# A change to a kernel

A Trainium2 kernel in Tile for eight cores. Each change is traced through the code before it is run; then its result is given, and at the end why.

## The inputs

From the reference program:

~~~python
kernel_name = 'mk_adj_resnorm_d4_adj_r2_0f46ea'
~~~

The reference program's inputs, by name, type and shape, before any split over the cores:

~~~text
x: bfloat16 [32, 256, 128]
adj: bfloat16 [256, 256]
L0_gnn_bias_in: bfloat16 [256, 128]
L0_gnn_bias_out: bfloat16 [256, 128]
L0_gnn_gate_w_in: bfloat16 [128, 1]
L0_gnn_gate_b_in: bfloat16 [256, 1]
L0_gnn_gate_w_out: bfloat16 [128, 1]
L0_gnn_gate_b_out: bfloat16 [256, 1]
L0_gnn_loop_gate: bfloat16 [128, 1]
L1_gnn_W1: bfloat16 [256, 128]
L1_gnn_b1: bfloat16 [256]
L1_gnn_g1: bfloat16 [256]
L1_gnn_be1: bfloat16 [256]
L1_gnn_W2: bfloat16 [128, 256]
L1_gnn_b2: bfloat16 [128]
L1_gnn_g2: bfloat16 [128]
L1_gnn_be2: bfloat16 [128]
L2_gnn_W: bfloat16 [128, 128]
L2_gnn_a: bfloat16 [256, 1]
L3_gnn_Wg0: bfloat16 [128, 128]
L3_gnn_bg0: bfloat16 [128]
L3_gnn_Wg1: bfloat16 [128, 128]
L3_gnn_bg1: bfloat16 [128]
L3_gnn_Wih: bfloat16 [4, 512, 128]
L3_gnn_Whh: bfloat16 [4, 512, 128]
L3_gnn_bih: bfloat16 [4, 512]
L3_gnn_bhh: bfloat16 [4, 512]
~~~

## The kernel

This version passes the check below. Parts that the changes do not touch are left out, as marked.

~~~python
import numpy as np
import ml_dtypes
import concourse.bass as bass
import concourse.tile as tile
from concourse import mybir
F32 = mybir.dt.float32
BF = mybir.dt.bfloat16
ACTF = mybir.ActivationFunctionType
ALU = mybir.AluOpType
AX = mybir.AxisListType
P = 128
B, N, D = 4, 256, 128
EPS = 1e-5
NEG = -1.0e30
GROUPS = [list(range(8))]
def input_shard_spec():
    return {"x": (("core_a", "core_b", "hbm"), None, None)}
def _sel_consts():
    out = np.zeros((32, 6), np.float32)
    for r in range(8):
        for k in range(4):
            out[r * 4 + k, k] = 1.0 / 8
        for k in range(2):
            out[r * 2 + k, 4 + k] = 1.0 / 8
    return out
def kernel(tc, ins, outs):
    nc = tc.nc
    out = outs[0][:, :, :]
    ins = {k: v[tuple(slice(None) for _ in v.shape)] for k, v in ins.items()}
    V, S, T, G = nc.vector, nc.scalar, nc.tensor, nc.gpsimd
    mm = T.matmul
    id_dram = nc.inline_tensor(np.eye(P, dtype=np.float32).astype(ml_dtypes.bfloat16), name="eye")
    sel_dram = nc.inline_tensor(_sel_consts(), name="sel")
    with tc.sbuf_pool(name="const", bufs=1) as cp, tc.sbuf_pool(name="work", bufs=2) as wp:
        def ct(shape, dt, name):
            return cp.tile(shape, dt, name=name)
        S.preload_act_table_set("natural_log_exp_and_others")
        ones = ct([P, 512], BF, "ones")
        V.memset(ones[:], 1.0)
        ident_t = ct([P, P], BF, "ident")
        ident = ident_t[:]
# ... lines 42 to 78 left out
        lb = ct([P, 16, D], BF, "lb")
# ... lines 80 to 99 left out
        every2 = ct([16, P], F32, "every2")
        def rsqrt(dst, src, shift):
            S.activation(dst, src, ACTF.Ln, bias=shift)
            S.activation(dst, dst, ACTF.Exp, scale=-0.5)
        fl = lambda t: t.rearrange("d b c p -> d (b c p)")
        GR = range(2)
        ET = mybir.EngineType
        order = tc.manual_schedule(engines={ET.PE, ET.Activation, ET.DVE, ET.Pool})
        order.__enter__()
        with tc.psum_pool(name="pp1", bufs=8) as pp:
            def pst(dt=F32, cols=512):
                return pp.tile([P, cols], dt, tag="ps", name="ps")
            def allreduce(stat, k, every, sel, fill):
                ps = pst()
                mm(ps[:k, 0:P], lhsT=stat, rhs=identf, start=True, stop=True)
                row = wp.tile([k, P], F32, name=f"strow{k}")
                V.tensor_copy(row[:], ps[:k, 0:P])
                with tc.collective(replica_groups=GROUPS, shared_outs=[every[:]], sems=1) as cc:
                    (recv,) = cc.sems
                    inc = cc.remote_dma_broadcast_einops(every[:], row[:], remote_sem=recv, repeat="R k c -> S (R k) c")
                    fill()
                    cc.wait_inc(recv, inc, acquire=[every[:]])
                ps2 = pst()
                mm(ps2[:, 0:k], lhsT=every[:], rhs=sel, start=True, stop=True)
                res = wp.tile([P, k], F32, name=f"stres{k}")
                V.tensor_copy(res[:], ps2[:, 0:k])
                return res
            pa = pst(BF, 512)
            pa4 = pa[:].rearrange("q (cm cn p) -> q cm cn p", cm=2, cn=2)
            for cm in range(2):
                for cn in range(2):
                    T.transpose(pa4[:, cm, cn, :], adj_sb[:, cn, cm::2], ident)
            adjT = ct([P, 2, 2, P], BF, "adjT")
            V.tensor_copy(adjT[:].rearrange("q a b p -> q (a b p)"), pa[:])
# ... lines 134 to 153 left out
            dneg = wp.tile([P, 2, P], BF, name="dneg")
# ... lines 155 to 170 left out
            gt = wp.tile([P, 3, B, 2], F32, name="gt")
            gtf = gt[:].rearrange("p k b c -> p (k b c)")
            S.activation(gtf, pg[:, 0:24], ACTF.Exp, scale=-1.0)
            an = wp.tile([P, 2, 2, P], BF, name="an")
# ... lines 175 to 180 left out
            gs = wp.tile([P, 4, B, 2], F32, name="gs")
# ... lines 182 to 187 left out
            def gate(k, c):
                return gs[:, k, :, c : c + 1].to_broadcast([P, B, D])
            pys = []
            for c in range(2):
                py = pst()
                for cm in range(2):
                    mm(py[:].rearrange("p (b d) -> p b d", b=B), lhsT=adjT[:, cm, c, :], rhs=x_sb[:, :, cm, :], start=(cm == 0), stop=(cm == 1))
                pys.append(py)
            tt = [[wp.tile([P, B, D], BF, name=f"t{k}") for k in range(4)] for c in range(2)]
            pms = [pst() for c in range(2)]
            for c in range(2):
                t1, t2, t3, t4 = tt[c]
                G.tensor_tensor(out=t4[:], in0=bio[:, 1, c : c + 1, :].to_broadcast([P, B, D]), in1=gate(1, c), op=ALU.mult)
                for b in range(B):
                    S.activation(t2[:, b, :], x_sb[:, b, c, :], ACTF.Copy, scale=gs[:, 2, b, c : c + 1])
                V.tensor_tensor(out=t3[:], in0=bio[:, 0, c : c + 1, :].to_broadcast([P, B, D]), in1=gate(0, c), op=ALU.mult)
                V.tensor_tensor(out=t1[:], in0=pys[c][:].rearrange("p (b d) -> p b d", b=B), in1=gate(3, c), op=ALU.mult)
# ... lines 205 to 207 left out
            anD = wp.tile([P, 2, 2, P], F32, name="anD")
            for cm in range(2):
                G.tensor_tensor(out=anD[:, cm], in0=an[:, cm], in1=dinv3, op=ALU.mult)
                S.activation(ahat[:, cm].rearrange("q c p -> q (c p)"), anD[:, cm].rearrange("q c p -> q (c p)"), ACTF.Copy, scale=dinv[:, N + cm : N + cm + 1])
            pw = pst(BF, 512)
            for k in range(2):
                T.transpose(pw[:, k * P : (k + 1) * P], w1[:, k, :], ident)
                T.transpose(pw[:, (2 + k) * P : (3 + k) * P], w2[:, k, :], ident)
            w12T = ct([P, 4, P], BF, "w12T")
            S.copy(w12T[:].rearrange("q k p -> q (k p)"), pw[:])
            x1 = ct([P, B, 2, D], BF, "x1")
            vs = [wp.tile([P, B, D], BF, name="v") for c in range(2)]
            mvs = [wp.tile([P, B, 2], F32, name="mv") for c in range(2)]
            rss = [wp.tile([P, B], F32, name="rs") for c in range(2)]
            nms = [wp.tile([P, B], F32, name="nm") for c in range(2)]
            def apply1(c):
                V.scalar_tensor_tensor(nms[c][:], mvs[c][:, :, 0], -1.0, rss[c][:], ALU.mult, ALU.mult)
                for b in range(B):
                    if b % 2:
                        S.activation(x1[:, b, c, :], vs[c][:, b, :], ACTF.Identity, bias=nms[c][:, b : b + 1], scale=rss[c][:, b : b + 1])
                    else:
                        V.tensor_scalar(x1[:, b, c, :], vs[c][:, b, :], mvs[c][:, b, 0:1], rss[c][:, b : b + 1], ALU.subtract, ALU.mult)
            for c in range(2):
                v = vs[c]
                V.scalar_tensor_tensor(v[:], pms[c][:].rearrange("p (b d) -> p b d", b=B), 0.0, x_sb[:, :, c, :], ALU.max, ALU.add)
                st = wp.tile([P, B, 6], F32, name="st")
# ... lines 234 to 243 left out
            st1 = wp.tile([P, 2, 2, 6], F32, name="st1")
# ... lines 245 to 258 left out
            wihT = ct([P, 16, P], BF, "wihT")
            whhT = ct([P, 16, P], BF, "whhT")
            def lstm_weights(src, dst, q, eng):
                pt = pst(BF, 512)
                for i in range(4):
                    T.transpose(pt[:, i * P : (i + 1) * P], src[:, 4 * q + i, :], ident)
                eng(dst[:, 4 * q : 4 * q + 4].rearrange("d g h -> d (g h)"), pt[:])
            def warm(n):
                pt = pst()
                for i in range(n):
                    mm(pt[:], lhsT=ident, rhs=ones[:], start=True, stop=True)
            x1T = ct([P, B, N], BF, "x1T")
            for h in range(2):
                px = pst(BF, 512)
                px4 = px[:].rearrange("d (b c p) -> d b c p", b=2, c=2)
                for b in range(2):
                    for c in range(2):
# ... lines 276 to 279 left out
            stat1 = wp.tile([P, 2, 2], F32, name="stat1")
            mv1 = wp.tile([P, 2, 2], F32, name="mv1")
# ... lines 282 to 289 left out
            def fill1():
# ... lines 291 to 293 left out
                prmT = wp.tile([P, 2], BF, name="prmT")
# ... lines 295 to 297 left out
                wl2T = wp.tile([P, P], BF, name="wl2T")
                V.tensor_copy(wl2T[:], pwt[:, 0:P])
                pwa = pst()
                mm(pwa[:, 0:2], lhsT=wl2T[:], rhs=prmT[:], start=True, stop=True)
                V.tensor_copy(wa1b[:], pwa[:, 0:1].to_broadcast([P, N]))
                V.tensor_copy(wa2b[:], pwa[:, 1:2].to_broadcast([P, P]))
                for q in range(4):
                    lstm_weights(whh, whhT, q, S.copy)
            psc = [[None, None] for g in GR]
            pcs = []
            def fill2():
                for g in GR:
                    pc = pst()
                    mm(pc[:], lhsT=cenm, rhs=x1T[:, 2 * g : 2 * g + 2].rearrange("d b n -> d (b n)"), start=True, stop=False)
                    pcs.append(pc)
                for g in GR:
                    for ci in range(2):
                        psc[g][ci] = pst()
                        mm(psc[g][ci][:].rearrange("p (b j) -> p b j", b=2), lhsT=ident, rhs=maskr[:, ci : ci + 1].rearrange("p a c q -> p a (c q)").to_broadcast([P, 2, N]), start=True, stop=False)
            def bn_coefs(res, k, gamma, beta):
                m2 = wp.tile([P, k], F32, name=f"m2_{k}")
                for i in range(k):
                    V.scalar_tensor_tensor(m2[:, i : i + 1], res[:, i : i + 1], res[:, i : i + 1], res[:, k + i : k + i + 1], ALU.mult, ALU.subtract)
                s = wp.tile([P, k], F32, name=f"s_{k}")
                S.activation(s[:], m2[:], ACTF.Ln, bias=eps_c, scale=-1.0)
                S.activation(s[:], s[:], ACTF.Exp, scale=-0.5)
                V.tensor_tensor(out=s[:], in0=s[:], in1=gamma, op=ALU.mult)
                u = wp.tile([P, k], F32, name=f"u_{k}")
                for i in range(k):
                    V.scalar_tensor_tensor(u[:, i : i + 1], res[:, i : i + 1], s[:, i : i + 1], beta[:, i : i + 1], ALU.mult, ALU.subtract)
                return s, u
            res1 = allreduce(stat1[:].rearrange("p a b -> p (a b)"), 4, every1, sel4, fill1)
            s1c, u1 = bn_coefs(res1, 2, prmF[:, 2:4], prmF[:, 4:6])
            t1c = wp.tile([P, 1], F32, name="t1c")
            V.tensor_scalar(t1c[:], u1[:, 0:1], -1.0, None, ALU.mult)
            hid = ct([P, 2, B * N], BF, "hid")
            o2 = ct([P, B * N], BF, "o2")
            st2 = wp.tile([P, 2, 6], F32, name="st2")
            for h in range(2):
                S.activation(hid[:, 0, h * 512 : (h + 1) * 512], z[0][h][:], ACTF.Relu, bias=t1c[:], scale=s1c[:, 0:1])
                V.tensor_scalar(hid[:, 1, h * 512 : (h + 1) * 512], z[1][h][:], s1c[:, 1:2], u1[:, 1:2], ALU.mult, ALU.max)
            for h in range(2):
                po = pst()
                for k in range(2):
                    mm(po[:], lhsT=w12T[:, 2 + k, :], rhs=hid[:, k, h * 512 : (h + 1) * 512], start=(k == 0), stop=(k == 1))
                V.bn_stats(st2[:, h, :], po[:])
                S.copy(o2[:, h * 512 : (h + 1) * 512], po[:])
            mv2 = wp.tile([P, 2], F32, name="mv2")
            V.bn_aggr(mv2[:], st2[:].rearrange("p h s -> p (h s)"))
            V.scalar_tensor_tensor(mv2[:, 1:2], mv2[:, 0:1], mv2[:, 0:1], mv2[:, 1:2], ALU.mult, ALU.add)
            res2 = allreduce(mv2[:], 2, every2, sel2, fill2)
            s2c, u2 = bn_coefs(res2, 1, prmF[:, 6:7], prmF[:, 7:8])
            cs2 = ct([P, P], BF, "cs2")
            V.tensor_scalar(cs2[:], cenm, s2c[:, 0:1], None, ALU.mult)
            cu2 = ct([P, P], BF, "cu2")
            V.tensor_scalar(cu2[:], cenm, u2[:, 0:1], -1.0, ALU.mult, ALU.mult)
            x2T = [ct([P, 2, 2, P], BF, f"x2T{g}") for g in GR]
            x3T = [ct([P, 2, N], BF, f"x3T{g}") for g in GR]
            hT = [ct([P, 2, N], BF, f"hT{g}") for g in GR]
            sq = [wp.tile([P, 512], BF, name="sq") for g in GR]
            rsT = [wp.tile([P, 512], F32, name="rsT") for g in GR]
            pvs = []
            for g in GR:
                mm(pcs[g][:], lhsT=cs2[:], rhs=o2[:, g * 512 : (g + 1) * 512], start=False, stop=False)
                mm(pcs[g][:], lhsT=cu2[:], rhs=ones[:], start=False, stop=True)
                S.activation(sq[g][:], pcs[g][:], ACTF.Square)
            for g in GR:
                pvs.append(pst())
                mm(pvs[g][:], lhsT=meanm, rhs=sq[g][:], start=True, stop=True)
                rsqrt(rsT[g][:], pvs[g][:], eps_c)
                V.tensor_tensor(out=fl(x2T[g][:]), in0=pcs[g][:], in1=rsT[g][:], op=ALU.mult)
            negms = [wp.tile([P, 2, 2], F32, name="negm") for g in GR]
            whs = [wp.tile([P, 4, D + 1], BF, name="wh") for g in GR]
            x2r = [wp.tile([P, 4, D], BF, name="x2r") for g in GR]
            def scores(g):
                xg = x2T[g]
                mx = wp.tile([P, 2, 2], F32, name="mx")
                for ci in range(2):
                    pc = psc[g][ci]
                    mm(pc[:], lhsT=wa2b[:], rhs=fl(xg[:]), start=False, stop=False)
                    for b in range(2):
                        mm(pc[:, b * N : (b + 1) * N], lhsT=xg[:, b, ci, :], rhs=wa1b[:], start=False, stop=(b == 1))
                    V.tensor_reduce(mx[:, ci, :], pc[:].rearrange("p (b j) -> p b j", b=2), AX.X, ALU.max)
                mn = wp.tile([P, 2, 2], F32, name="mn")
                V.tensor_scalar(mn[:], mx[:], -0.2, None, ALU.mult)
                V.scalar_tensor_tensor(negms[g][:], mx[:], -1.0, mn[:], ALU.mult, ALU.min)
            def rows(g):
                xg = x2T[g]
                G.memset(whs[g][:, :, D : D + 1], 1.0)
                pwh = pst()
                for k in range(4):
                    mm(pwh[:, k * P : (k + 1) * P], lhsT=xg[:, k // 2, k % 2, :], rhs=wl2[:], start=True, stop=True)
                S.copy(whs[g][:, :, 0:D], pwh[:].rearrange("p (k o) -> p k o", k=4))
                px = pst(BF, 512)
                for k in range(4):
                    T.transpose(px[:, k * P : (k + 1) * P], xg[:, k // 2, k % 2, :], ident)
                S.copy(x2r[g][:].rearrange("p k o -> p (k o)"), px[:])
            exs = {}
            def soft(g, b):
                ex = [wp.tile([P, 2, N], BF, name=f"ex{k}") for k in range(3)]
                for ci in range(2):
                    for k, sc in enumerate((1.0, 0.2)):
                        S.activation(ex[k][:, ci, :], psc[g][ci][:, b * N : (b + 1) * N], ACTF.Exp, bias=negms[g][:, ci, b : b + 1], scale=sc)
                exs[g, b] = ex
            def soft2(g, b):
                ex = exs[g, b]
                V.tensor_tensor(out=ex[2][:], in0=ex[0][:], in1=ex[1][:], op=ALU.max)
                pt = pst(BF, 512)
                pt4 = pt[:].rearrange("j (a c i) -> j a c i", a=2, c=2)
                for ci in range(2):
                    for cj in range(2):
                        T.transpose(pt4[:, cj, ci, :], ex[2][:, ci, cj * P : (cj + 1) * P], ident)
                exs[g, b] = pt
            vv = [wp.tile([P, 4, D], F32, name="v3") for g in GR]
            mv3 = [wp.tile([P, 4, 2], F32, name="mv3") for g in GR]
            def attend(g, b):
                pT = wp.tile([P, 2, 2, P], BF, name="pT")
                V.tensor_copy(pT[:].rearrange("j a c i -> j (a c i)"), exs[g, b][:])
                pv = pst()
                pv3 = pv[:, 0 : 2 * (D + 1)].rearrange("p (c o) -> p c o", c=2)
                for ci in range(2):
                    for cj in range(2):
                        mm(pv3[:, ci, :], lhsT=pT[:, cj, ci, :], rhs=whs[g][:, 2 * b + cj, :], start=(cj == 0), stop=(cj == 1))
                exs[g, b] = pv3
            def residual(g, b):
                pv3 = exs[g, b]
                rsm = wp.tile([P, 2], F32, name="rsm")
                st = wp.tile([P, 2, 6], F32, name="st3")
                V.reciprocal(rsm[:], pv3[:, :, D])
                for ci in range(2):
                    k = 2 * b + ci
                    V.scalar_tensor_tensor(vv[g][:, k, :], pv3[:, ci, 0:D], rsm[:, ci : ci + 1], x2r[g][:, k, :], ALU.mult, ALU.add)
                for ci in range(2):
                    V.bn_stats(st[:, ci, :], vv[g][:, 2 * b + ci, :])
                for ci in range(2):
                    V.bn_aggr(mv3[g][:, 2 * b + ci, :], st[:, ci, :])
            x3 = [ct([P, 2, 2, D], BF, f"x3r{g}") for g in GR]
            def norm3(g):
                rs = wp.tile([P, 4], F32, name="rs3")
                rsqrt(rs[:], mv3[g][:, :, 1], eps_c)
                nm = wp.tile([P, 4], F32, name="nm3")
                V.scalar_tensor_tensor(nm[:], mv3[g][:, :, 0], -1.0, rs[:], ALU.mult, ALU.mult)
                for k in (0, 2, 1, 3):
                    if k < 2:
                        S.activation(x3[g][:, 0, k, :], vv[g][:, k, :], ACTF.Identity, bias=nm[:, k : k + 1], scale=rs[:, k : k + 1])
                    else:
                        V.tensor_scalar(x3[g][:, 1, k - 2, :], vv[g][:, k, :], mv3[g][:, k, 0:1], rs[:, k : k + 1], ALU.subtract, ALU.mult)
            agg = {}
            def aggregate(g, src, name):
                pa_ = pst()
                dst = wp.tile([P, 2, 2, P], BF, name=name)
                for b in range(2):
                    for cm in range(2):
                        mm(pa_[:, b * N : (b + 1) * N], lhsT=src[:, b, cm, :], rhs=adjf[cm], start=(cm == 0), stop=(cm == 1))
                for b in range(2):
                    (V.tensor_copy if b else S.copy)(dst[:, b].rearrange("d c p -> d (c p)"), pa_[:, b * N : (b + 1) * N])
                agg[g, name] = dst
            def conv0(g):
                ph = pst()
                ph4 = ph[:].rearrange("p (b c o) -> p b c o", b=2, c=2)
                for c in range(2):
                    for cm in range(2):
                        mm(ph4[:, :, c, :], lhsT=adjT[:, cm, c, :], rhs=bg[:, 0:1, :].to_broadcast([P, 2, D]), start=(c == 0 and cm == 0), stop=False)
                h1 = wp.tile([P, 2, 2, D], BF, name="h1")
                for b in range(2):
                    for c in range(2):
                        mm(ph4[:, b, c, :], lhsT=agg[g, "a1"][:, b, c, :], rhs=wg[:, 0, :], start=False, stop=(b == 1 and c == 1))
                S.activation(h1[:, 0], ph4[:, 0], ACTF.Relu)
                V.tensor_scalar(h1[:, 1], ph4[:, 1], 0.0, None, ALU.max)
                agg[g, "h1"] = h1
            def conv1(g):
                ph = pst()
                for cm in range(2):
                    mm(ph[:].rearrange("o (b n) -> o b n", b=2), lhsT=bg[:, 1, :], rhs=adjT[:, cm : cm + 1].rearrange("q a c p -> q a (c p)").to_broadcast([P, 2, N]), start=(cm == 0), stop=False)
                mm(ph[:], lhsT=wg[:, 1, :], rhs=fl(agg[g, "a2"][:]), start=False, stop=True)
                for b in range(2):
                    src = ph[:, b * N : (b + 1) * N].rearrange("d (c p) -> d c p", c=2)
                    dst = hT[g][:, b].rearrange("d (p c) -> d c p", c=2)
                    if b:
                        V.tensor_scalar(dst, src, 0.0, None, ALU.max)
                    else:
                        S.activation(dst, src, ACTF.Relu)
            def x3_T(g):
                px = pst(BF, 512)
                for k in range(4):
                    T.transpose(px[:, k * P : (k + 1) * P], x3[g][:, k // 2, k % 2, :], ident)
                V.tensor_copy(x3T[g][:].rearrange("d b (p c) -> d b c p", c=2), px[:].rearrange("d (b c p) -> d b c p", b=2, c=2))
            scores(0)
            rows(0)
            scores(1)
            soft(0, 0)
            soft2(0, 0)
            soft(0, 1)
            rows(1)
            attend(0, 0)
            soft2(0, 1)
            residual(0, 0)
            soft(1, 0)
            attend(0, 1)
            soft2(1, 0)
            residual(0, 1)
            attend(1, 0)
            norm3(0)
            soft(1, 1)
            soft2(1, 1)
            aggregate(0, x3[0], "a1")
            residual(1, 0)
            attend(1, 1)
            conv0(0)
            residual(1, 1)
            aggregate(0, agg[0, "h1"], "a2")
            norm3(1)
            S.preload_act_table_set("sigmoid_and_others")
            conv1(0)
            aggregate(1, x3[1], "a1")
            conv0(1)
            aggregate(1, agg[1, "h1"], "a2")
            conv1(1)
            x3_T(0)
            x3_T(1)
        SLOT = [1, 0, 3, 2]
        gath = [ct([P, 8, 3 * D], BF, f"gath{g}") for g in range(2)]
        gath3 = ct([P, 8, 2 * D], BF, "gath3")
        out5 = out.rearrange("(r g b) (q k) d -> (b q) r g (k d)", g=2, b=2, k=4)
        with tc.psum_pool(name="pp2", bufs=1, reuse_waits="tile") as pp:
            class Step:
                def __init__(self, g, p, t, b0=0, nb=2):
                    self.g, self.p, self.t, self.nb = g, p, t, nb
                    nw = N // p
                    self.n = nb * nw
                    self.xv = hT[g][:, b0 : b0 + nb, t : t + p * (nw - 1) + 1 : p]
                    self.slots = [1, 2, 3] if t == 0 else [0, 1, 2, 3]
                def x_part(self):
                    self.gp = pp.tile([P, 4, 256], F32, tag="gp", name="gp", bufs=3)
                    for s in self.slots:
                        w = 4 * (self.p - 1) + SLOT[s]
                        n = self.n
                        mm(self.gp[:, s, 0:n], lhsT=lb[:, w, :], rhs=ones[:, 0:n], start=(s in (self.slots[0], 2)), stop=False)
                        mm(self.gp[:, s, 0:n].rearrange("h (b w) -> h b w", b=self.nb), lhsT=wihT[:, w, :], rhs=self.xv, start=False, stop=(self.t == 0 and s in (1, 3)))
                def h_part(self, prev):
                    for s in self.slots:
                        w = 4 * (self.p - 1) + SLOT[s]
                        mm(self.gp[:, s, 0 : self.n], lhsT=whhT[:, w, :], rhs=prev.hn[:, 0 : self.n], start=False, stop=(s in (1, 3)))
                def gates(self, prev=None):
                    n, gp = self.n, self.gp
                    self.sg = wp.tile([P, 3, 256], BF, name="sg", bufs=4)
                    s0 = self.slots[0]
                    S.activation(self.sg[:, s0:3, 0:n], gp[:, s0:3, 0:n], ACTF.Sigmoid)
                    self.cg = prev.cn if prev else wp.tile([P, 2, 256], BF, name="cg", bufs=6)
                    S.activation(self.cg[:, 1, 0:n], gp[:, 3, 0:n], ACTF.Tanh)
                def products(self):
                    n = self.n
                    self.cn = wp.tile([P, 2, 256], BF, name="cg", bufs=6)
                    if self.t == 0:
                        V.tensor_tensor(out=self.cn[:, 0, 0:n], in0=self.sg[:, 1, 0:n], in1=self.cg[:, 1, 0:n], op=ALU.mult)
                    else:
                        self.pr = wp.tile([P, 2, 256], BF, name="prd", bufs=4)
                        V.tensor_tensor(out=self.pr[:, :, 0:n], in0=self.sg[:, 0:2, 0:n], in1=self.cg[:, :, 0:n], op=ALU.mult)
                def cell(self):
                    n = self.n
                    if self.t > 0:
                        V.tensor_tensor(out=self.cn[:, 0, 0:n], in0=self.pr[:, 0, 0:n], in1=self.pr[:, 1, 0:n], op=ALU.add)
                def tanh_c(self):
                    self.tch = wp.tile([P, 256], BF, name="tch", bufs=4)
                    S.activation(self.tch[:, 0 : self.n], self.cn[:, 0, 0 : self.n], ACTF.Tanh)
                def hidden(self):
                    n, nb = self.n, self.nb
                    if self.t == self.p - 1:
                        V.tensor_tensor(out=self.xv, in0=self.sg[:, 2, 0:n].rearrange("h (b w) -> h b w", b=nb), in1=self.tch[:, 0:n].rearrange("h (b w) -> h b w", b=nb), op=ALU.mult)
                    else:
                        self.hn = wp.tile([P, 256], BF, name="hn", bufs=4)
                        V.tensor_tensor(out=self.hn[:, 0:n], in0=self.sg[:, 2, 0:n], in1=self.tch[:, 0:n], op=ALU.mult)
            ones_ = [Step(g, 1, 0, b, 1) for g in GR for b in range(2)]
            for k in range(3):
                ones_[k].x_part()
            ones_[0].gates()
            ones_[0].products()
            for k in range(1, 4):
                if k == 3:
                    ones_[3].x_part()
                ones_[k].gates()
                ones_[k].products()
                ones_[k - 1].tanh_c()
                ones_[k - 1].hidden()
            steps = [[Step(g, p, t) for p in range(2, 5) for t in range(p)] for g in GR]
            K = len(steps[0])
            def feed(g, k):
                if k >= K:
                    return
                s = steps[g][k]
                if s.t == 0:
                    s.x_part()
                else:
                    s.h_part(steps[g][k - 1])
                if s.t + 1 < s.p:
                    steps[g][k + 1].x_part()
            def final_products(g, nodes):
                pf = pp.tile([P, 512], F32, tag="pf", name="pf", bufs=2)
                for src in (x3T, hT):
                    for i, r in enumerate(nodes):
                        mm(pf[:, i * P : (i + 1) * P], lhsT=src[g][:, :, r::4], rhs=cenm, start=(src is x3T and i == 0), stop=(src is hT and i == len(nodes) - 1))
                return pf
            def final_norm(pf, k, dst):
                st = wp.tile([P, 3, 6], F32, name="stf")
                mv = wp.tile([P, 3, 2], F32, name="mvf")
                va = wp.tile([P, 3], F32, name="va")
                def stats(i):
                    V.bn_stats(st[:, i, :], pf[:, i * P : (i + 1) * P])
                    V.bn_aggr(mv[:, i, :], st[:, i, :])
                def power():
                    V.tensor_scalar(va[:, 0:k], mv[:, 0:k, 1], EPS, None, ALU.add)
                    G.tensor_tensor(out=va[:, 0:k], in0=va[:, 0:k], in1=mhalf[:, 0:k], op=ALU.pow)
                def scale(i):
                    V.tensor_scalar(dst[:, i * P : (i + 1) * P], pf[:, i * P : (i + 1) * P], mv[:, i, 0:1], va[:, i : i + 1], ALU.subtract, ALU.mult)
                return [lambda i=i: stats(i) for i in range(k)] + [power] + [lambda i=i: scale(i) for i in range(k)]
            def send(src, dst):
                with tc.collective(replica_groups=GROUPS, shared_outs=[dst], sems=1) as cc:
                    (recv,) = cc.sems
                    inc = cc.remote_dma_broadcast_einops(dst, src, remote_sem=recv, repeat="R p f -> S p R f")
                    cc.wait_inc(recv, inc, acquire=[dst])
            early = []
            def early_send(g):
                send(fins[g][:], gath[g][:])
                nc.sync.dma_start(out=out5[:, :, g, 0 : 3 * D], in_=gath[g][:])
            fins = [wp.tile([P, 3 * D], BF, name="fin") for g in GR]
            feed(0, 0)
            for k in range(K):
                a, b = steps[0][k], steps[1][k]
                pa_ = steps[0][k - 1] if a.t else None
                pb_ = steps[1][k - 1] if b.t else None
                bprev = steps[1][k - 1] if k else ones_[3]
                a.gates(pa_)
                a.products()
                bprev.tanh_c()
                bprev.hidden()
                feed(1, k)
                if k > 0 and b.p == 4 and b.t == 0:
                    for g in GR:
                        early += final_norm(final_products(g, range(3)), 3, fins[g]) + [lambda g=g: early_send(g)]
                a.cell()
                a.tanh_c()
                a.hidden()
                feed(0, k + 1)
                if early and not (b.p == 4 and b.t == 0):
                    for f in early[:4]:
                        f()
                    del early[:4]
                b.gates(pb_)
                b.products()
                b.cell()
                if early and not (b.p == 4 and b.t == 0):
                    for f in early[:4]:
                        f()
                    del early[:4]
            fin3 = wp.tile([P, 2 * D], BF, name="fin3")
            pf0 = final_products(0, [3])
            n0 = final_norm(pf0, 1, fin3[:, 0:D])
            steps[1][K - 1].tanh_c()
            steps[1][K - 1].hidden()
            n0[0]()
            n0[1]()
# ... lines 659 to 661 left out
            n1[1]()
            n0[2]()
            n1[2]()
            for f in early:
                f()
            send(fin3[:], gath3[:])
            for g in range(2):
                (nc.sync if g else nc.scalar).dma_start(out=out5[:, :, g, 3 * D :], in_=gath3[:, :, g * D : (g + 1) * D])
        order.__exit__(None, None, None)
~~~

## The check

Each version is built for the chip and then run in the instruction-level simulator with its race detector on. The run must end, and the outputs must be finite and agree with the reference within bounds. A version can fail by a data race, a semaphore race, a deadlock, NaN or inf, wrong values, a read of memory that it has not written, or a refusal by the build. The simulator fills memory that was never written with NaN and refuses most reads of bytes that still belong to an earlier tile. Tile gives a tile its slot at its first write; tiles of one tag take their slots in the order in which the code first writes them, while other ready work may be reordered; a deadlock over slots is found when the kernel is built.

## Change 1, to the kernel above

~~~diff
--- before.py
+++ after.py
@@ -106,9 +106,13 @@
         ET = mybir.EngineType
         order = tc.manual_schedule(engines={ET.PE, ET.Activation, ET.DVE, ET.Pool})
         order.__enter__()
-        with tc.psum_pool(name="pp1", bufs=8) as pp:
+        with tc.psum_pool(name="pp1", bufs=7) as pp:
             def pst(dt=F32, cols=512):
                 return pp.tile([P, cols], dt, tag="ps", name="ps")
+            def warm(n, cols=512):
+                pt = pp.tile([P, 512], F32, tag="warm", name="warm", bufs=1)
+                for i in range(n):
+                    mm(pt[:, 0:cols], lhsT=ones[:, 0:P], rhs=ones[:, 0:cols], start=True, stop=True)
             def allreduce(stat, k, every, sel, fill):
                 ps = pst()
                 mm(ps[:k, 0:P], lhsT=stat, rhs=identf, start=True, stop=True)
@@ -124,6 +128,7 @@
                 res = wp.tile([P, k], F32, name=f"stres{k}")
                 V.tensor_copy(res[:], ps2[:, 0:k])
                 return res
+            warm(5)
             pa = pst(BF, 512)
             pa4 = pa[:].rearrange("q (cm cn p) -> q cm cn p", cm=2, cn=2)
             for cm in range(2):
@@ -193,6 +198,7 @@
                 for cm in range(2):
                     mm(py[:].rearrange("p (b d) -> p b d", b=B), lhsT=adjT[:, cm, c, :], rhs=x_sb[:, :, cm, :], start=(cm == 0), stop=(cm == 1))
                 pys.append(py)
+            warm(1)
             tt = [[wp.tile([P, B, D], BF, name=f"t{k}") for k in range(4)] for c in range(2)]
             pms = [pst() for c in range(2)]
             for c in range(2):
@@ -213,6 +219,7 @@
             for k in range(2):
                 T.transpose(pw[:, k * P : (k + 1) * P], w1[:, k, :], ident)
                 T.transpose(pw[:, (2 + k) * P : (3 + k) * P], w2[:, k, :], ident)
+            warm(4)
             w12T = ct([P, 4, P], BF, "w12T")
             S.copy(w12T[:].rearrange("q k p -> q (k p)"), pw[:])
             x1 = ct([P, B, 2, D], BF, "x1")
@@ -263,10 +270,6 @@
                 for i in range(4):
                     T.transpose(pt[:, i * P : (i + 1) * P], src[:, 4 * q + i, :], ident)
                 eng(dst[:, 4 * q : 4 * q + 4].rearrange("d g h -> d (g h)"), pt[:])
-            def warm(n):
-                pt = pst()
-                for i in range(n):
-                    mm(pt[:], lhsT=ident, rhs=ones[:], start=True, stop=True)
             x1T = ct([P, B, N], BF, "x1T")
             for h in range(2):
                 px = pst(BF, 512)
@@ -303,6 +306,7 @@
                 V.tensor_copy(wa2b[:], pwa[:, 1:2].to_broadcast([P, P]))
                 for q in range(4):
                     lstm_weights(whh, whhT, q, S.copy)
+                warm(1)
             psc = [[None, None] for g in GR]
             pcs = []
             def fill2():
@@ -310,10 +314,11 @@
                     pc = pst()
                     mm(pc[:], lhsT=cenm, rhs=x1T[:, 2 * g : 2 * g + 2].rearrange("d b n -> d (b n)"), start=True, stop=False)
                     pcs.append(pc)
-                for g in GR:
-                    for ci in range(2):
-                        psc[g][ci] = pst()
-                        mm(psc[g][ci][:].rearrange("p (b j) -> p b j", b=2), lhsT=ident, rhs=maskr[:, ci : ci + 1].rearrange("p a c q -> p a (c q)").to_broadcast([P, 2, N]), start=True, stop=False)
+                warm(2)
+            def masks(g):
+                for ci in range(2):
+                    psc[g][ci] = pst()
+                    mm(psc[g][ci][:].rearrange("p (b j) -> p b j", b=2), lhsT=ident, rhs=maskr[:, ci : ci + 1].rearrange("p a c q -> p a (c q)").to_broadcast([P, 2, N]), start=True, stop=False)
             def bn_coefs(res, k, gamma, beta):
                 m2 = wp.tile([P, k], F32, name=f"m2_{k}")
                 for i in range(k):
@@ -333,6 +338,7 @@
             hid = ct([P, 2, B * N], BF, "hid")
             o2 = ct([P, B * N], BF, "o2")
             st2 = wp.tile([P, 2, 6], F32, name="st2")
+            warm(4)
             for h in range(2):
                 S.activation(hid[:, 0, h * 512 : (h + 1) * 512], z[0][h][:], ACTF.Relu, bias=t1c[:], scale=s1c[:, 0:1])
                 V.tensor_scalar(hid[:, 1, h * 512 : (h + 1) * 512], z[1][h][:], s1c[:, 1:2], u1[:, 1:2], ALU.mult, ALU.max)
@@ -342,6 +348,7 @@
                     mm(po[:], lhsT=w12T[:, 2 + k, :], rhs=hid[:, k, h * 512 : (h + 1) * 512], start=(k == 0), stop=(k == 1))
                 V.bn_stats(st2[:, h, :], po[:])
                 S.copy(o2[:, h * 512 : (h + 1) * 512], po[:])
+                masks(h)
             mv2 = wp.tile([P, 2], F32, name="mv2")
             V.bn_aggr(mv2[:], st2[:].rearrange("p h s -> p (h s)"))
             V.scalar_tensor_tensor(mv2[:, 1:2], mv2[:, 0:1], mv2[:, 0:1], mv2[:, 1:2], ALU.mult, ALU.add)
@@ -357,30 +364,38 @@
             sq = [wp.tile([P, 512], BF, name="sq") for g in GR]
             rsT = [wp.tile([P, 512], F32, name="rsT") for g in GR]
             pvs = []
+            warm(2)
             for g in GR:
                 mm(pcs[g][:], lhsT=cs2[:], rhs=o2[:, g * 512 : (g + 1) * 512], start=False, stop=False)
                 mm(pcs[g][:], lhsT=cu2[:], rhs=ones[:], start=False, stop=True)
-                S.activation(sq[g][:], pcs[g][:], ACTF.Square)
+            S.activation(sq[0][:], pcs[0][:], ACTF.Square)
+            xc = wp.tile([P, 512], BF, name="xc")
+            V.tensor_copy(xc[:], pcs[1][:])
+            V.tensor_tensor(out=sq[1][:], in0=xc[:], in1=xc[:], op=ALU.mult)
             for g in GR:
                 pvs.append(pst())
                 mm(pvs[g][:], lhsT=meanm, rhs=sq[g][:], start=True, stop=True)
+                warm(1)
                 rsqrt(rsT[g][:], pvs[g][:], eps_c)
+            def norm2(g):
                 V.tensor_tensor(out=fl(x2T[g][:]), in0=pcs[g][:], in1=rsT[g][:], op=ALU.mult)
             negms = [wp.tile([P, 2, 2], F32, name="negm") for g in GR]
             whs = [wp.tile([P, 4, D + 1], BF, name="wh") for g in GR]
             x2r = [wp.tile([P, 4, D], BF, name="x2r") for g in GR]
+            mxs = [wp.tile([P, 2, 2], F32, name="mx") for g in GR]
             def scores(g):
                 xg = x2T[g]
-                mx = wp.tile([P, 2, 2], F32, name="mx")
                 for ci in range(2):
                     pc = psc[g][ci]
                     mm(pc[:], lhsT=wa2b[:], rhs=fl(xg[:]), start=False, stop=False)
                     for b in range(2):
                         mm(pc[:, b * N : (b + 1) * N], lhsT=xg[:, b, ci, :], rhs=wa1b[:], start=False, stop=(b == 1))
-                    V.tensor_reduce(mx[:, ci, :], pc[:].rearrange("p (b j) -> p b j", b=2), AX.X, ALU.max)
+                    V.tensor_reduce(mxs[g][:, ci, :], pc[:].rearrange("p (b j) -> p b j", b=2), AX.X, ALU.max)
+            def maxima(g):
                 mn = wp.tile([P, 2, 2], F32, name="mn")
-                V.tensor_scalar(mn[:], mx[:], -0.2, None, ALU.mult)
-                V.scalar_tensor_tensor(negms[g][:], mx[:], -1.0, mn[:], ALU.mult, ALU.min)
+                V.tensor_scalar(mn[:], mxs[g][:], -0.2, None, ALU.mult)
+                V.scalar_tensor_tensor(negms[g][:], mxs[g][:], -1.0, mn[:], ALU.mult, ALU.min)
+            prow = {}
             def rows(g):
                 xg = x2T[g]
                 G.memset(whs[g][:, :, D : D + 1], 1.0)
@@ -388,9 +403,10 @@
                 for k in range(4):
                     mm(pwh[:, k * P : (k + 1) * P], lhsT=xg[:, k // 2, k % 2, :], rhs=wl2[:], start=True, stop=True)
                 S.copy(whs[g][:, :, 0:D], pwh[:].rearrange("p (k o) -> p k o", k=4))
+            def rows2(g):
                 px = pst(BF, 512)
                 for k in range(4):
-                    T.transpose(px[:, k * P : (k + 1) * P], xg[:, k // 2, k % 2, :], ident)
+                    T.transpose(px[:, k * P : (k + 1) * P], x2T[g][:, k // 2, k % 2, :], ident)
                 S.copy(x2r[g][:].rearrange("p k o -> p (k o)"), px[:])
             exs = {}
             def soft(g, b):
@@ -450,7 +466,7 @@
                     for cm in range(2):
                         mm(pa_[:, b * N : (b + 1) * N], lhsT=src[:, b, cm, :], rhs=adjf[cm], start=(cm == 0), stop=(cm == 1))
                 for b in range(2):
-                    (V.tensor_copy if b else S.copy)(dst[:, b].rearrange("d c p -> d (c p)"), pa_[:, b * N : (b + 1) * N])
+                    (V.tensor_copy if b and g else S.copy)(dst[:, b].rearrange("d c p -> d (c p)"), pa_[:, b * N : (b + 1) * N])
                 agg[g, name] = dst
             def conv0(g):
                 ph = pst()
@@ -462,8 +478,11 @@
                 for b in range(2):
                     for c in range(2):
                         mm(ph4[:, b, c, :], lhsT=agg[g, "a1"][:, b, c, :], rhs=wg[:, 0, :], start=False, stop=(b == 1 and c == 1))
-                S.activation(h1[:, 0], ph4[:, 0], ACTF.Relu)
-                V.tensor_scalar(h1[:, 1], ph4[:, 1], 0.0, None, ALU.max)
+                if g:
+                    S.activation(h1[:, 0], ph4[:, 0], ACTF.Relu)
+                    V.tensor_scalar(h1[:, 1], ph4[:, 1], 0.0, None, ALU.max)
+                else:
+                    S.activation(fl(h1[:]), ph[:], ACTF.Relu)
                 agg[g, "h1"] = h1
             def conv1(g):
                 ph = pst()
@@ -473,7 +492,7 @@
                 for b in range(2):
                     src = ph[:, b * N : (b + 1) * N].rearrange("d (c p) -> d c p", c=2)
                     dst = hT[g][:, b].rearrange("d (p c) -> d c p", c=2)
-                    if b:
+                    if b and g:
                         V.tensor_scalar(dst, src, 0.0, None, ALU.max)
                     else:
                         S.activation(dst, src, ACTF.Relu)
@@ -482,69 +501,40 @@
                 for k in range(4):
                     T.transpose(px[:, k * P : (k + 1) * P], x3[g][:, k // 2, k % 2, :], ident)
                 V.tensor_copy(x3T[g][:].rearrange("d b (p c) -> d b c p", c=2), px[:].rearrange("d (b c p) -> d b c p", b=2, c=2))
-            scores(0)
-            rows(0)
-            scores(1)
-            soft(0, 0)
-            soft2(0, 0)
-            soft(0, 1)
-            rows(1)
-            attend(0, 0)
-            soft2(0, 1)
-            residual(0, 0)
-            soft(1, 0)
-            attend(0, 1)
-            soft2(1, 0)
-            residual(0, 1)
-            attend(1, 0)
-            norm3(0)
-            soft(1, 1)
-            soft2(1, 1)
-            aggregate(0, x3[0], "a1")
-            residual(1, 0)
-            attend(1, 1)
-            conv0(0)
-            residual(1, 1)
-            aggregate(0, agg[0, "h1"], "a2")
-            norm3(1)
-            S.preload_act_table_set("sigmoid_and_others")
-            conv1(0)
-            aggregate(1, x3[1], "a1")
-            conv0(1)
-            aggregate(1, agg[1, "h1"], "a2")
-            conv1(1)
-            x3_T(0)
-            x3_T(1)
-        SLOT = [1, 0, 3, 2]
-        gath = [ct([P, 8, 3 * D], BF, f"gath{g}") for g in range(2)]
-        gath3 = ct([P, 8, 2 * D], BF, "gath3")
-        out5 = out.rearrange("(r g b) (q k) d -> (b q) r g (k d)", g=2, b=2, k=4)
-        with tc.psum_pool(name="pp2", bufs=1, reuse_waits="tile") as pp:
+            SLOT = [2, 1, 0, 3]
             class Step:
-                def __init__(self, g, p, t, b0=0, nb=2):
-                    self.g, self.p, self.t, self.nb = g, p, t, nb
+                def __init__(self, tile_, banks, width, g, p, t, b=0, nb=2, q=None):
+                    self.tile_, self.width, self.g, self.p, self.t, self.nb = tile_, width, g, p, t, nb
                     nw = N // p
-                    self.n = nb * nw
-                    self.xv = hT[g][:, b0 : b0 + nb, t : t + p * (nw - 1) + 1 : p]
-                    self.slots = [1, 2, 3] if t == 0 else [0, 1, 2, 3]
+                    lo, hi = (0, nw) if q is None else (q * nw // 2, (q + 1) * nw // 2)
+                    self.n = nb * (hi - lo)
+                    self.xv = hT[g][:, b : b + nb, t + lo * p : t + p * (hi - 1) + 1 : p]
+                    self.slots = [0, 2, 3] if t == 0 else [0, 1, 2, 3]
+                    self.first = (0,) if banks == 1 else (0, 2)
+                    self.ends = (3,) if banks == 1 else (self.slots[-3] if t else 0, 3)
                 def x_part(self):
-                    self.gp = pp.tile([P, 4, 256], F32, tag="gp", name="gp", bufs=3)
+                    self.gp = self.tile_()[:].rearrange("p (s n) -> p s n", s=4) if self.width == 128 else self.tile_()
+                    n = self.n
                     for s in self.slots:
                         w = 4 * (self.p - 1) + SLOT[s]
-                        n = self.n
-                        mm(self.gp[:, s, 0:n], lhsT=lb[:, w, :], rhs=ones[:, 0:n], start=(s in (self.slots[0], 2)), stop=False)
-                        mm(self.gp[:, s, 0:n].rearrange("h (b w) -> h b w", b=self.nb), lhsT=wihT[:, w, :], rhs=self.xv, start=False, stop=(self.t == 0 and s in (1, 3)))
+                        mm(self.gp[:, s, 0:n], lhsT=lb[:, w, :], rhs=ones[:, 0:n], start=(s in self.first), stop=False)
+                        mm(self.gp[:, s, 0:n].rearrange("h (b w) -> h b w", b=self.nb), lhsT=wihT[:, w, :], rhs=self.xv, start=False, stop=(self.t == 0 and s in self.ends))
                 def h_part(self, prev):
                     for s in self.slots:
                         w = 4 * (self.p - 1) + SLOT[s]
-                        mm(self.gp[:, s, 0 : self.n], lhsT=whhT[:, w, :], rhs=prev.hn[:, 0 : self.n], start=False, stop=(s in (1, 3)))
+                        mm(self.gp[:, s, 0 : self.n], lhsT=whhT[:, w, :], rhs=prev.hn[:, 0 : self.n], start=False, stop=(s in self.ends))
                 def gates(self, prev=None):
                     n, gp = self.n, self.gp
                     self.sg = wp.tile([P, 3, 256], BF, name="sg", bufs=4)
-                    s0 = self.slots[0]
-                    S.activation(self.sg[:, s0:3, 0:n], gp[:, s0:3, 0:n], ACTF.Sigmoid)
                     self.cg = prev.cn if prev else wp.tile([P, 2, 256], BF, name="cg", bufs=6)
-                    S.activation(self.cg[:, 1, 0:n], gp[:, 3, 0:n], ACTF.Tanh)
+                    S.activation(self.cg[:, 1, 0:n], gp[:, 0, 0:n], ACTF.Tanh)
+                    if self.t == 0:
+                        S.activation(self.sg[:, 1:3, 0:n], gp[:, 2:4, 0:n], ACTF.Sigmoid)
+                    else:
+                        S.activation(self.sg[:, 0:2, 0:n], gp[:, 1:3, 0:n], ACTF.Sigmoid)
+                def out_gate(self):
+                    if self.t > 0:
+                        S.activation(self.sg[:, 2, 0 : self.n], self.gp[:, 3, 0 : self.n], ACTF.Sigmoid)
                 def products(self):
                     n = self.n
                     self.cn = wp.tile([P, 2, 256], BF, name="cg", bufs=6)
@@ -567,19 +557,86 @@
                     else:
                         self.hn = wp.tile([P, 256], BF, name="hn", bufs=4)
                         V.tensor_tensor(out=self.hn[:, 0:n], in0=self.sg[:, 2, 0:n], in1=self.tch[:, 0:n], op=ALU.mult)
-            ones_ = [Step(g, 1, 0, b, 1) for g in GR for b in range(2)]
-            for k in range(3):
-                ones_[k].x_part()
-            ones_[0].gates()
-            ones_[0].products()
-            for k in range(1, 4):
-                if k == 3:
-                    ones_[3].x_part()
-                ones_[k].gates()
-                ones_[k].products()
-                ones_[k - 1].tanh_c()
-                ones_[k - 1].hidden()
-            steps = [[Step(g, p, t) for p in range(2, 5) for t in range(p)] for g in GR]
+            norm2(0)
+            scores(0)
+            norm2(1)
+            maxima(0)
+            rows(0)
+            rows2(0)
+            scores(1)
+            maxima(1)
+            warm(2)
+            soft(0, 0)
+            soft2(0, 0)
+            soft(0, 1)
+            rows(1)
+            attend(0, 0)
+            soft2(0, 1)
+            soft(1, 0)
+            residual(0, 0)
+            warm(2)
+            attend(0, 1)
+            soft2(1, 0)
+            soft(1, 1)
+            rows2(1)
+            residual(0, 1)
+            warm(2)
+            attend(1, 0)
+            soft2(1, 1)
+            norm3(0)
+            residual(1, 0)
+            aggregate(0, x3[0], "a1")
+            attend(1, 1)
+            warm(1)
+            conv0(0)
+            residual(1, 1)
+            warm(1)
+            aggregate(0, agg[0, "h1"], "a2")
+            norm3(1)
+            warm(1)
+            S.preload_act_table_set("sigmoid_and_others")
+            conv1(0)
+            aggregate(1, x3[1], "a1")
+            x3_T(0)
+            warm(1)
+            first0 = [Step(pst, 4, 128, 0, 1, 0, b, 1, q) for b in range(2) for q in range(2)]
+            first0[0].x_part()
+            first0[1].x_part()
+            conv0(1)
+            first0[0].gates()
+            first0[0].products()
+            aggregate(1, agg[1, "h1"], "a2")
+            first0[2].x_part()
+            first0[1].gates()
+            first0[1].products()
+            first0[0].tanh_c()
+            first0[0].hidden()
+            first0[3].x_part()
+            conv1(1)
+            x3_T(1)
+            for k in range(2, 4):
+                first0[k].gates()
+                first0[k].products()
+                first0[k - 1].tanh_c()
+                first0[k - 1].hidden()
+            first0[3].tanh_c()
+            first0[3].hidden()
+        gath = [ct([P, 8, 3 * D], BF, f"gath{g}") for g in range(2)]
+        gath3 = ct([P, 8, 2 * D], BF, "gath3")
+        out5 = out.rearrange("(r g b) (q k) d -> (b q) r g (k d)", g=2, b=2, k=4)
+        with tc.psum_pool(name="pp2", bufs=1, reuse_waits="tile") as pp:
+            def gp_tile():
+                return pp.tile([P, 4, 256], F32, tag="gp", name="gp", bufs=3)
+            steps = [[Step(gp_tile, 2, 256, g, p, t) for p in range(2, 5) for t in range(p)] for g in GR]
+            first1 = [Step(gp_tile, 2, 256, 1, 1, 0, b, 1) for b in range(2)]
+            for f in first1:
+                f.x_part()
+            first1[0].gates()
+            first1[0].products()
+            first1[1].gates()
+            first1[1].products()
+            first1[0].tanh_c()
+            first1[0].hidden()
             K = len(steps[0])
             def feed(g, k):
                 if k >= K:
@@ -620,12 +677,16 @@
                 send(fins[g][:], gath[g][:])
                 nc.sync.dma_start(out=out5[:, :, g, 0 : 3 * D], in_=gath[g][:])
             fins = [wp.tile([P, 3 * D], BF, name="fin") for g in GR]
+            def trickle(n):
+                for f in early[:n]:
+                    f()
+                del early[:n]
             feed(0, 0)
             for k in range(K):
                 a, b = steps[0][k], steps[1][k]
                 pa_ = steps[0][k - 1] if a.t else None
                 pb_ = steps[1][k - 1] if b.t else None
-                bprev = steps[1][k - 1] if k else ones_[3]
+                bprev = steps[1][k - 1] if k else first1[1]
                 a.gates(pa_)
                 a.products()
                 bprev.tanh_c()
@@ -635,21 +696,18 @@
                     for g in GR:
                         early += final_norm(final_products(g, range(3)), 3, fins[g]) + [lambda g=g: early_send(g)]
                 a.cell()
+                a.out_gate()
                 a.tanh_c()
                 a.hidden()
                 feed(0, k + 1)
-                if early and not (b.p == 4 and b.t == 0):
-                    for f in early[:4]:
-                        f()
-                    del early[:4]
+                trickle(2)
                 b.gates(pb_)
                 b.products()
                 b.cell()
-                if early and not (b.p == 4 and b.t == 0):
-                    for f in early[:4]:
-                        f()
-                    del early[:4]
+                b.out_gate()
+                trickle(2)
             fin3 = wp.tile([P, 2 * D], BF, name="fin3")
+            trickle(len(early))
             pf0 = final_products(0, [3])
             n0 = final_norm(pf0, 1, fin3[:, 0:D])
             steps[1][K - 1].tanh_c()
@@ -662,8 +720,6 @@
             n1[1]()
             n0[2]()
             n1[2]()
-            for f in early:
-                f()
             send(fin3[:], gath3[:])
             for g in range(2):
                 (nc.sync if g else nc.scalar).dma_start(out=out5[:, :, g, 3 * D :], in_=gath3[:, :, g * D : (g + 1) * D])
~~~

### Trace

1. Hunks in order.
- `pp1` goes from 8 to 7 "ps" banks; `warm` gets its own tag with bufs=1.
- `warm(5)`, `warm(1)`, `warm(4)` and later calls are added; the old `warm` is removed.
- `fill2` keeps only `pcs`; `masks(g)` creates `psc` inside the `po` loop.
- `sq[1]` goes through a new tile `xc`; `norm2`, `maxima` and `rows2` are split out; `mxs` replaces `mx`.
- The g=0 evacuations of `aggregate`, `conv0` and `conv1` move to ScalarE.
- `SLOT`, `Step` and `gates` are rewritten; `out_gate` is new.
- The phase order changes; `first0` runs in `pp1`, `first1` in `pp2`.
- `trickle(2)` replaces the drains of four.

2. Warm tiles. 7 + 1 = 8 banks, exactly PSUM. `warm` reads `ones`, which `V.memset(ones[:], 1.0)` writes near the top, and `[:, 0:P]` lies within its 512 columns. Each call makes a new tile on one slot, written only by TensorE; the next call waits only for earlier matmuls of the same engine. Nothing reads the product. The old name could be called in left-out lines; the new signature still takes `warm(n)`.

3. Seven slots around `masks`. Do `z`, `po` and `psc` fit? Four `z` tiles are live, `po` h=0 is 5, `psc[0][0]` and `psc[0][1]` are 6 and 7. `po` h=1 needs a slot freed, a `z`'s or that of `po` h=0. All four `hid` instructions stand before the loop on ScalarE and VectorE and depend on nothing later, so the `z` tiles free. At `allreduce(mv2...)`: four `psc`, `ps`, two `pcs` make 7. `ps2` needs `ps` back, which `V.tensor_copy(row[:], ps[:k, 0:P])` gives before `fill()`.

4. `pvs`. Four `psc` + two `pcs` + `pvs[0]` make 7, so `pvs[1]` waits. The sole reader of `pvs[0]` is the Ln in `rsqrt(rsT[0]...)`. ScalarE has Square, Ln 0, Exp 0, Ln 1 in that order; Ln 0 needs only the matmul already ahead on TensorE. `sq[1]` comes from VectorE's `xc`, independent of `pvs[0]`'s release. No cycle.

5. Attention order. `norm2(0)` writes `x2T[0]` before `scores(0)`; `norm2(1)` precedes `scores(1)` and `rows(1)`. `maxima(g)` writes `negms[g]` before `soft(g, 0)`. `rows2(1)` writes `x2r[1]` before `residual(1, 0)`, and `rows(1)` writes `whs[1]` before `attend(1, 0)`. Slots: at `rows2(0)`, four `psc`, `pwh`, `px` are 6 at most, with `pcs[1]` freed by `norm2(1)`. At `rows2(1)`, two `psc[1]`, `pt`, `pv`, `px` are about 5. For "ex0", two buffers: `soft(1, 1)` needs (0,1)'s tile, released by the max in `soft2(0, 1)`, placed earlier on VectorE.

6. Numerics of `xc`: the centred value is rounded to bf16 before squaring; `sq` was already bf16, and `x2T` still uses `pcs`. The averaged variance hardly moves. `fl(h1[:])` against `ph[:]` keeps the order (b c o). Relu, Copy, Tanh and Sigmoid follow `S.preload_act_table_set("sigmoid_and_others")`; the last Ln/Exp, in `norm3(1)`, comes before it.

7. Gate permutation. Old slots 0 to 3 held weights 1, 0, 3, 2, with tanh on weight 2. New `SLOT = [2, 1, 0, 3]`: slot 0 is weight 2, slot 1 weight 1, slot 2 weight 0, slot 3 weight 3. For t=0, `sg[:, 1:3]` takes slots 2:4, weights 0 and 3, as before. For t>0, `sg[:, 0:2]` takes slots 1:3, weights 1 and 0, as before; `out_gate` fills `sg[:, 2]` from weight 3. Is it filled before `hidden`? `a.out_gate()` precedes `a.hidden()`; `b.out_gate()` ends the trip and `bprev.hidden()` is in the next, the last step's after the loop.

8. `first0` flags. `Step(pst, 4, 128, 0, 1, 0, b, 1, q)` passes banks=4, so `self.first` is (0, 2) although the four 128-column slots share one 2 KiB bank. Does slot 2's start destroy slot 0? The Trainium skill's PSUM page says the first-matmul flag clears the bank's written bits, not the data. Slot 0's bias and `wihT` matmuls are both finished when slot 2 starts, and t=0 has no `h_part`. Slot 2 overwrites then adds; slot 3 finds clear bits, overwrites, then adds. All four `first0` steps have t=0, so values stand.

9. Two-bank steps. Slots 0,1 fill one bank and 2,3 the other. t=0: slots [0, 2, 3], starts 0 and 2, stops (0, 3). t>0: `slots[-3]` is 1, stops (1, 3) come in `h_part`. Each bank has one start, on its first matmul.

10. Index check: p=1, q=1 gives lo=128, hi=256, n=128, columns 128:256 of `hT[0]`. For p=3, q None: nw=85, n=170, as before. `conv1(0)` writes `hT[0]` before `first0[0].x_part()`; all `first0` hiddens are issued before `feed(0, 0)`. `first1[1].hidden()` runs as `bprev` at k=0, before `feed(1, 0)`.

11. Does the longer-lived `gp` tile, read last by `out_gate`, deadlock three slots? Take k=3 (p=3, t=1). At `feed(1, 3)`: `steps[0][3]` (held to `a.out_gate`), `steps[0][4]`, `steps[1][3]` are live; `steps[1][4].x_part` waits. Its `h_part` has already gone ahead on TensorE. ScalarE before `a.out_gate` has only `a.gates` and `bprev.tanh_c`, fed by earlier matmuls and VectorE work. So `a.out_gate` runs and the slot frees. `feed(0, 3)` on the previous trip placed `a`'s `h_part` ahead too.

12. The symmetric wait: at trip k=2 `feed(0, 3)` writes `steps[0][4]`, with `steps[0][3]`, `steps[1][2]`, `steps[1][3]` live. It waits for `b.gates` of `steps[1][2]`, whose matmuls precede; ScalarE reaches it after `a.tanh_c`, which needs `a.cell` only. At a boundary, k=4 to 5: `steps[0][5]`, `steps[0][6]` and `steps[1][4]` are three. At the first trip, `first1[0]` frees before `feed(0, 0)`'s second `gp`. At k=8, `feed(0, 9)` returns.

13. SBUF rotation: "sg" has 4 buffers; `a`, `b`, and `bprev` use at most three. "cg" has 6; at a t=0 step two are taken per group, with the previous `cn` of the other group still live, below 6. `tch` and `hn` stay within 4.

14. `trickle`. `early` gets 16 entries at k=5. Two calls of 2 over k=5..8 drain 16. Each group's order is stats, power, scale, send, unchanged. `pf` has two buffers; `trickle(len(early))` precedes `pf0`, so group 0's scales free its slot first. The bn_stats at k=5 follow the matmuls that fill `pf`. `del early[:n]` edits the same list that `+=` extends.

15. Left out (partly `fill1`, and the `z` and `pms` lines): their slot use under seven banks cannot be seen; the printed part shows four `z` leaving three banks, with fill1's tiles each evacuated before the next pair.

16. Weighing. No printed access reads bytes before their writer, no flag loses a partial sum, and each slot wait ends in an instruction not behind it. The riskiest new access is the `gp` slot held by `a.out_gate()` across `feed(1, k)`; it closes because ScalarE reaches `a.out_gate()` after only `a.gates` and `bprev.tanh_c()`. Next is slot 2's start in `first0`, closed by t=0. A pass is forecast, with the unseen seven-bank stretch the remaining doubt.

Verdict before the run: it passes the check (chance of passing: 80 in 100).

### Result

The version passed the check.

## Why change 1 passed

A near version deadlocked:

~~~text
concourse.bass_interp.DeadlockException: Deadlock detected!
Tile pf_1421 (needed by I-1422, InstMatmult from kernel.py::655) is waiting for a slot of tag 'pf' (without tag= or offset=, a tile's tag is its name) of pool 'pp2' (bufs=2); all of that tag's slots are held by pf_1240, pf_1408.
If the tiles on a line above must be live at the same time, raise bufs= for their tag or give some of them another tag.
Core 0, ins I-1423, InstMatmult from kernel.py::655 deadlocked waiting for instruction I-1422, InstMatmult from kernel.py::655 to start in instruction I-1423
[cut]
~~~

From that version to this one:

~~~diff
--- before.py
+++ after.py
@@ -701,11 +701,12 @@
                 a.hidden()
                 feed(0, k + 1)
-                trickle(1)
+                trickle(2)
                 b.gates(pb_)
                 b.products()
                 b.cell()
                 b.out_gate()
-                trickle(1)
+                trickle(2)
             fin3 = wp.tile([P, 2 * D], BF, name="fin3")
+            trickle(len(early))
             pf0 = final_products(0, [3])
             n0 = final_norm(pf0, 1, fin3[:, 0:D])
@@ -720,6 +721,4 @@
             n0[2]()
             n1[2]()
-            for f in early:
-                f()
             send(fin3[:], gath3[:])
             for g in range(2):
~~~

The place where the near version broke is the two-slot "pf" tag in `pp2`. At k=5 `final_products` fills both slots, one per group, and puts 16 entries in `early` (eight per group: three stats, power, three scales, one send). A slot frees only when its scales have run. After the loop two more tiles are needed: `pf0`, and likely one for group 1 in the partly left-out lines.

With `trickle(2)` called twice on trips k=5 to 8, 4 × 4 = 16 entries go out, so both slots are free before `pf0`.

The near version's `trickle(1)` issued 8: group 0's only. Its slot went to `pf0`, likely `pf_1408`; group 1's stayed, likely `pf_1240`. The next tile, `pf_1421`, needed it, but the readers that would free it stood in `for f in early:`, after `n1[1]()`, which by `final_norm` works on the statistics of that very tile, and `n1[2]()`, which reads the tile itself. Engine order is fixed by `manual_schedule`, so the wait closes on itself. The message gives the rule: a tile waits for a slot of its tag, and both slots were held.

By count `early` is empty at `trickle(len(early))`, so that line is a safeguard: issued there, even left-over entries would precede `pf0`. The starting kernel drained up to 8 per trip after k=5, and was safe too.

On a chip. No chip run of this version is shown, and a pass in the simulator leaves that open.

The trace in hindsight. Step 14 decided it with "Two calls of 2 over k=5..8 drain 16", which recounts correctly. The same step gives the wrong reason in "`trickle(len(early))` precedes `pf0`, so group 0's scales free its slot first": by its own count the list is empty there and the `trickle(2)` calls freed both slots. It also missed the second late tile and group 1's slot, where the near version stopped. Step 16 ranked the `gp` slot riskiest; the near run points to "pf". Step 6 is false where it has Relu and Copy follow the sigmoid preload: the Relu of `conv0(0)` and the copies of both `aggregate(0, ...)` calls stand before it. By the Trainium skill's page "ScalarE: Activation LUTs", cheap functions such as relu and copy are in every table set, so its conclusion stands. In step 11, "Its `h_part`" holds of `steps[1][3]` only; that of `steps[1][4]` is issued in `feed(1, 4)`. Step 12 is false in "which needs `a.cell` only": at k=2 `a.t` is 0, `cell` issues nothing, and `a.tanh_c` needs `a.products`. Step 15 rested on left-out lines. The pass settles for the build and the simulator the seven-bank stretch and the `gp` wait.

To carry over. When deferred readers of a tile are spread over loop trips under a fixed engine order, count the entries issued before the next tile of that tag is first written, and check that no reader left over stands behind an instruction needing that tile.
